# A change to a kernel

A Trainium2 kernel in Tile. Each change is traced through the code before it is run; then its result is given, and at the end why.

## The inputs

From the reference program:

~~~python
kernel_name = 'mk_gps_d2_gnn_r8_627e7e'
~~~

The reference program's inputs, by name, type and shape:

~~~text
x: float32 [1250, 512]
src: int32 [40000]
dst: int32 [40000]
edge_attr_64: float32 [40000, 64]
L0_gnn_W_l: float32 [512, 512]
L0_gnn_b_l: float32 [512]
L0_gnn_W_r: float32 [512, 512]
L0_gnn_gamma: float32 [512]
L0_gnn_beta: float32 [512]
L0_mix_W_qk: float32 [1024, 512]
L0_ffn_attn_norm_w: float32 [512]
L0_ffn_wq: float32 [512, 512]
L0_ffn_wk: float32 [512, 512]
L0_ffn_wv: float32 [512, 512]
L0_ffn_wo: float32 [512, 512]
L0_ffn_ffn_norm_w: float32 [512]
L0_ffn_router_w: float32 [512, 8]
L0_ffn_w1: float32 [8, 512, 2048]
L0_ffn_w2: float32 [8, 2048, 512]
L1_gnn_u: float32 [1, 16]
L1_gnn_W1: float32 [576, 1024]
L1_gnn_b1: float32 [1024]
L1_gnn_W2: float32 [1024, 512]
L1_gnn_b2: float32 [512]
L1_mix_w_qkv: float32 [512, 1536]
L1_mix_proj_mat: float32 [8, 64, 64]
L1_mix_w_proj: float32 [512, 512]
L1_mix_b_proj: float32 [512]
L1_ffn_router_w: float32 [512, 8]
L1_ffn_w1: float32 [8, 512, 256]
L1_ffn_b1: float32 [8, 256]
L1_ffn_w2: float32 [8, 256, 512]
L1_ffn_b2: float32 [8, 512]
~~~

## The kernel

This version passes the check below. Parts that the changes do not touch are left out, as marked.

~~~python
import contextlib
import numpy as np
import concourse.bass as bass
import concourse.tile as tile
from concourse import mybir
F32 = mybir.dt.float32
F32R = mybir.dt.float32r
F16 = mybir.dt.float16
BF16 = mybir.dt.bfloat16
I32 = mybir.dt.int32
U32 = mybir.dt.uint32
AF = mybir.ActivationFunctionType
OP = mybir.AluOpType
AX = mybir.AxisListType
PSUM = bass.MemoryType.PSUM
DRAM = bass.MemoryType.DRAM
IND = bass.IndirectOffsetOnAxis
P = 125
NT = 10
N = P * NT
D = 512
KB = D // 128
CH = ((0, 500), (500, 500), (1000, 250))
NE = 40000
EG = 80
EJ = 4
EW = 38
EH = 8
# ... lines 29 to 31 left out
BS, BT, BM = 3, 3, 1
# ... lines 33 to 39 left out
class Gps:
    def __init__(self, tc, I, out, caps0, caps1, upto=99, dump=None):
        self.tc, self.nc, self.I, self.out = tc, tc.nc, I, out
        self.caps0, self.caps1 = caps0, caps1
        self.upto, self.dump = upto, dump or {}
        self.n = 0
    def pool(self, name, bufs=1, side=None, space=None):
        kw = {} if space is None else {"space": space}
        if side is not None:
            kw["side"] = side
        if space is not DRAM:
            kw["reuse_waits"] = "tile"
        return self.tc.tile_pool(name=name, bufs=bufs, **kw)
    def nm(self, s):
        self.n += 1
        return f"{s}_{self.n}"
    def split(self, hi, lo, src, hi_eng="act", lo_eng="dve"):
        nc = self.nc
        if hi_eng == "act":
            nc.scalar.activation(hi, src, AF.Copy)
        elif hi_eng == "dve":
            nc.vector.tensor_copy(hi, src)
        else:
            nc.gpsimd.tensor_copy(hi, src)
        e = nc.vector if lo_eng == "dve" else nc.gpsimd
        e.tensor_tensor(lo, src, hi.bitcast(F32), op=OP.subtract)
# ... lines 66 to 80 left out
    def load_w(self, raw_pool, pool, src, m, tag, dma=None, lo_eng="dve", hi_eng="act", kb=KB, raw_tag="wraw"):
# ... lines 82 to 84 left out
        for k in range(kb):
            raw = raw_pool.tile([128, m], F32, tag=raw_tag, name=self.nm(raw_tag))
            (dma or nc.sync).dma_start(raw, src[:, k, :])
            self.split(hi[:, k, :], lo[:, k, :], raw, lo_eng=lo_eng, hi_eng=hi_eng)
        return hi, lo
    def mm3(self, out, terms, start=True, stop=True):
        nc = self.nc
        seq = []
        for (ah, al), (bh, bl) in terms:
            seq += [(ah, bh), (ah, bl), (al, bh)]
        for i, (a, b) in enumerate(seq):
            nc.tensor.matmul(out, a, b, start=start and i == 0, stop=stop and i == len(seq) - 1)
# ... lines 97 to 99 left out
    def emit(self):
        nc, tc = self.nc, self.tc
        with contextlib.ExitStack() as es:
# ... lines 103 to 108 left out
            for name, shape, d in (("iota", [128, EH], F32), ("tri", [P, P], BF16), ("one", [P, 128], BF16),
                                   ("caps", [128, 2, EH], F32), ("e2", [2 * EH, EH], F32), ("tok", [P, NT], F32)):
                C[name] = c.tile(shape, d, name="c" + name)
                nc.scalar.dma_start(C[name], self.I["c_" + name])
            self.rdeg = self.dram.tile([1, N], F32, name="rdeg")
            self.B = self.dram.tile([EH * N, D + 4], F32, name="B")
            self.layer0()
    def layer0(self):
        nc, tc, I = self.nc, self.tc, self.I
        keep = contextlib.ExitStack()
        with contextlib.ExitStack() as es:
            acc = self.acc = self.dram.tile([N, D], F32, name="acc")
            self.t0 = self.dram.tile([N, D], F32, name="t0d")
            with contextlib.ExitStack() as e2:
                pT = e2.enter_context(self.pool("l0t"))
                xT = self.xT = (pT.tile([128, KB, N], F32R, name="xTh"), pT.tile([128, KB, N], F32R, name="xTl"))
                right = contextlib.ExitStack()
                pN = right.enter_context(self.pool("l0n", side="right"))
                self.xN = (pN.tile([P, NT, D], F32R, name="xNh"), pN.tile([P, NT, D], F32R, name="xNl"))
                pA = right.enter_context(self.pool("l0a", side="right"))
                self.A = pA.tile([P, N * NT], F16, name="A")
                self.front(pA)
                pM = e2.enter_context(self.pool("l0m"))
                mT = (pM.tile([128, KB, N], F32R, name="mTh"), pM.tile([128, KB, N], F32R, name="mTl"))
# ... lines 133 to 136 left out
                self.edge = keep.enter_context(self.pool("edge", side="right"))
                self.at1 = es.enter_context(self.pool("at1", side="right"))
                self.prepare()
                hp = contextlib.ExitStack()
                pH = hp.enter_context(self.pool("l0h", side="right"))
                hT = pH.tile([128, KB, N], F32, name="hT")
                self.gnn0(mT, hT, Wr)
            slots = es.enter_context(self.pool("slots", bufs=12))
            U = self.pre0(hT, slots)
# ... lines 146 to 152 stand in the diff
            self.edge_general()
            self.layer1()
    def edges(self, pA, one, wk, ps):
        nc, tc, I, ident = self.nc, self.tc, self.I, self.ident
        io = self.io = pA.tile([P, P + EW * NT], F16, name="io")
        nc.scalar.dma_start(io, I["iota16"])
        ep = contextlib.ExitStack()
        tmp = ep.enter_context(self.pool("fre", side="right"))
        t = lambda s, w=P * EJ: tmp.tile([EG, w], F32, name="e" + s)
        sf, df, sh, sl, dr, ky, st = t("sf"), t("df"), t("sh"), t("sl"), t("dr"), t("ky"), t("st", 4)
        si = tmp.tile([EG, P * EJ], I32, name="si")
        di = tmp.tile([EG, P * EJ], I32, name="di")
        nc.scalar.dma_start(di, I["dst"])
        nc.scalar.dma_start(si, I["src"])
# ... lines 167 to 170 left out
        nc.vector.tensor_scalar(st[:, 0:1], st[:, 0:1], float(N - EW), None, op0=OP.min)
        nc.vector.tensor_tensor(st[:, 2:3], st[:, 1:2], st[:, 0:1], op=OP.subtract)
        nc.vector.tensor_scalar(st[:, 3:4], st[:, 0:1], float(NT), None, op0=OP.mult)
        nc.vector.tensor_scalar(dr, df, st[:, 0:1], None, op0=OP.subtract)
        nc.vector.tensor_scalar(sh, sf, 1.0 / P, -62.0 / P, op0=OP.mult, op1=OP.add)
        nc.vector.tensor_scalar(sh, sh, MAGIC, None, op0=OP.add)
        nc.vector.tensor_scalar(sh, sh, MAGIC, None, op0=OP.subtract)
        nc.vector.scalar_tensor_tensor(sl, sh, -float(P), sf, op0=OP.mult, op1=OP.add)
# ... lines 179 to 186 left out
        for v, dst in ((ky, kyT), (sl, slT), (dr, drT)):
            pt = ps.tile([P, EJ, EG], F32, tag="mm", name=self.nm("pe"))
            for j in range(EJ):
                nc.tensor.transpose(pt[:, j, :], v[:, j * P:(j + 1) * P], ident[:EG, :EG])
            nc.scalar.activation(dst, pt, AF.Copy)
        nsl = pA.tile([P, EA, EG], F32, name="nsl")
        nc.scalar.activation(nsl, slT[:, :EA, :], AF.Copy, scale=-1.0)
        nc.scalar.dma_start(self.drd, drT.rearrange("p a b -> p (a b)"))
        pb = ps.tile([1, 3, EG], F32, tag="mm", name="pb")
        for j, k in enumerate((0, 3, 2)):
            nc.tensor.transpose(pb[:, j, :], st[:, k:k + 1], ident[:EG, :EG])
        nc.vector.tensor_copy(self.baseI, pb[:, 0, :])
        nc.vector.tensor_copy(base10, pb[:, 1, :])
        nc.vector.tensor_reduce(self.span, pb[:, 2, :], AX.X, OP.max)
        ep.close()
        adds = []
        def group(g, psh):
            a = wk.tile([P, EJ, P], F16, tag="oa", bufs=4, name=self.nm("oa"))
            for j in range(EJ):
                if j < EA:
                    sq = wk.tile([P, P], F16, tag="sq", bufs=4, name=self.nm("sq"))
                    nc.scalar.activation(sq, io[:, :P], AF.Square, bias=nsl[:, j, g:g + 1])
                    nc.scalar.activation(a[:, j, :], sq, AF.Relu, scale=-1.0, bias=1.0)
# ... lines 210 to 216 left out
            with tc.issue_after(adds[-3].ins) if len(adds) > 2 else contextlib.nullcontext():
                at = nc.vector.value_load(base10[:, g:g + 1], min_val=0, max_val=(N - EW) * NT)
# ... lines 219 to 221 left out
    def front(self, pA):
        nc, tc, I = self.nc, self.tc, self.I
        A, ident, xT, xN = self.A, self.ident, self.xT, self.xN
        es = contextlib.ExitStack()
        one = es.enter_context(self.pool("fr1", bufs=1))
        wk = es.enter_context(self.pool("frw", bufs=2))
        nc.gpsimd.memset(A, 0.0)
        psm = es.enter_context(self.pool("psm", bufs=2, space=PSUM))
# ... lines 230 to 264 left out
        W = {}
# ... lines 266 to 273 left out
            k32 = wk.tile([P, D], F32, tag="k32", name=self.nm("k32"))
# ... lines 275 to 301 left out
        Q = {}
# ... lines 303 to 310 left out
            q32 = wk.tile([128, 500], F32, tag="k32", name=self.nm("q32"))[:, :n]
# ... lines 312 to 348 left out
    def neighbours(self, pA, mT):
        nc, tc, I = self.nc, self.tc, self.I
        A, xN = self.A, self.xN
        Av = A.rearrange("p (d s) -> p s d", s=NT)
        with contextlib.ExitStack() as es:
# ... lines 354 to 356 left out
            ps = es.enter_context(self.pool("psa", bufs=4, space=PSUM))
# ... lines 358 to 391 left out
    def general(self, mT, flag):
# ... lines 393 to 395 left out
        with contextlib.ExitStack() as es:
# ... lines 397 to 399 left out
            ps = es.enter_context(self.pool("psge", space=PSUM))
# ... lines 401 to 404 left out
            pb = ps.tile([P, EG], F32, tag="s", name="gpb")
# ... lines 406 to 411 left out
            W = BK * NB // NT
            acc = one.tile([P, W, NT], F32, name="gacc")
            rd = one.tile([128, W], F32, name="grd")
# ... lines 415 to 450 left out
    def gnn0(self, mT, hT, Wr):
        nc, tc, I, xT, ident = self.nc, self.tc, self.I, self.xT, self.ident
        with contextlib.ExitStack() as es:
            one = es.enter_context(self.pool("g01"))
            wk = es.enter_context(self.pool("g0w", bufs=2))
            ps = es.enter_context(self.pool("psg", bufs=6, space=PSUM))
# ... lines 457 to 484 left out
    def pre0(self, hT, slots):
        nc, tc, I, ident, acc = self.nc, self.tc, self.I, self.ident, self.acc
        U = [[slots.tile([128, 2, N], F32R, tag="s", name=f"u{k}{h}") for h in range(2)] for k in range(2)]
        with contextlib.ExitStack() as es:
            one = es.enter_context(self.pool("p01", side="right"))
            wk = es.enter_context(self.pool("p0w", bufs=2, side="right"))
            ps = es.enter_context(self.pool("psp", bufs=2, space=PSUM))
# ... lines 492 to 533 left out
        nc, I, one = self.nc, self.I, self.at1
# ... lines 535 to 543 left out
    def attention(self, U, slots):
        nc, tc, I, ident = self.nc, self.tc, self.I, self.ident
        HP, DH = 4, 64
        CW = 4 * P
        cs, pair = self.cs, self.pair
        with contextlib.ExitStack() as es:
# ... lines 550 to 554 left out
            psT = es.enter_context(self.pool("psT", bufs=BT, space=PSUM))
# ... lines 556 to 588 left out
            def scores(hp, h, i):
# ... lines 590 to 592 left out
                for c, o in enumerate(range(0, n, CW)):
                    e = min(o + CW, n)
                    w = e - o + (e - o) % 2
                    S = psS.tile([P, CW], F32, tag="S", name=self.nm("S"))
# ... lines 597 to 609 left out
                    t = wk.tile([P, CW], F32, tag="P", bufs=BP, name=self.nm("P"))
# ... lines 611 to 651 left out
            side = self.edge_sums(wk, psT)
# ... lines 653 to 662 left out
            def first(n):
# ... lines 664 to 667 left out
                if h == 0:
                    st["rs"] = [wk.tile([P, 2, DH], F32, tag="rs", bufs=3, name=self.nm("rs")) for b in range(2)]
                    st["acc"] = wk.tile([128, 2 * P], F32, tag="oa", name=self.nm("oa"))
                ps = []
# ... lines 672 to 678 left out
            for n, (hp, q, h) in enumerate(items):
# ... lines 680 to 690 left out
                if n + 1 < len(items):
                    nxt = first(n + 1)
# ... lines 693 to 702 left out
            for u in side:
                u()
            self.rt0.ranks(self.caps0, wk, psM, "m")
    def ffn0_in(self, aT, slots, wk, psM, psT, later):
        nc, I, acc = self.nc, self.I, self.acc
# ... lines 708 to 712 left out
        wo = [slots.tile([128, KB, D], F32R, tag="s", name="wo" + s) for s in "hl"]
        for k in range(KB):
            self.split(wo[0][:, k], wo[1][:, k], wraw[:, k], lo_eng="pool")
        rt = self.rt0 = Router(self, 0, I["rw0"])
        def pair(n, o):
            at = slots.tile([128, 2, KB, 2 * P], F32R, tag="s", name=self.nm("at"))
            a = aT[:, :, o * P:(o + 2) * P]
            hi = nc.scalar.activation(at[:, 0], a, AF.Copy)
            nc.gpsimd.tensor_tensor(at[:, 1], a, at.bitcast(F32)[:, 0], op=OP.subtract)
            HR = slots.tile([P, 2, 2 * D + 4], F32, tag="s", name=self.nm("H"))
            H, rows = HR[:, :, D + 4:], HR[:, :, :D + 4]
            t = slice(o * P, (o + 2) * P)
# ... lines 725 to 727 left out
            def out(k):
                pt = psT.tile([P, D], F32, tag="t", name=self.nm("wo"))
                s = slice(k * P, (k + 1) * P)
                self.mm3(pt, [((at[:, 0, hp, s], at[:, 1, hp, s]), (wo[0][:, hp], wo[1][:, hp])) for hp in range(KB)])
                h, t = H[:, k, :], slice((o + k) * P, (o + k + 1) * P)
# ... lines 733 to 735 left out
                nc.gpsimd.dma_start(acc[t, :], h, accum_op=OP.add)
# ... lines 737 to 744 left out
            later.append((n + 2, lambda: rt.turn(rows, at, psT)))
            later.append((n + 2, lambda: rt.choose(o, rows, at, wk, psM, "m")))
        return pair
    def fill(self, z, most, after):
# ... lines 749 to 751 left out
        with self.tc.issue_after(after):
            for e in range(EH):
                r = -(-most // 116)
                dst = self.B[e * N:e * N + 116 * r, :].rearrange("(p r) d -> p r d", r=r)
                nc.scalar.dma_start(dst, z.unsqueeze(1).to_broadcast([116, r, D + 4]))
    def refill(self, rows, most):
        nc = self.nc
        with self.pool("fill2") as p:
            z = p.tile([116, 4], F32, name="z2")
            nc.gpsimd.memset(z, FAR)
            for e in range(EH):
# ... lines 763 to 769 stand in the diff
        _, ers = nc.values_load_multi_w_load_instructions(rt.erI, engines=[mybir.EngineType.SP], min_val=0, max_val=EH - 1)
        with contextlib.ExitStack() as es:
            wk = es.enter_context(self.pool("mow", bufs=2))
            psY = es.enter_context(self.pool("psY", space=PSUM))
            psH = es.enter_context(self.pool("psH", bufs=2, space=PSUM))
            psT = es.enter_context(self.pool("psX", bufs=2, space=PSUM))
            def piece(src, er, f, shape, name):
                raw = wk.tile([128, fb * D], F32, tag="raw", bufs=nb + 1, name=self.nm("raw"))
                nc.sync.dma_start(raw, src[bass.ds(er * nf + f, 1)].rearrange("o p x -> (o p) x"))
                p = [wk.tile([128, fb * D], F32R, tag="w" + h, bufs=nb + 1, name=self.nm(name + h)) for h in "hl"]
                self.split(p[0], p[1], raw)
                return [q.rearrange("p (a b) -> p a b", a=shape) for q in p]
            E = {}
            def take(r):
                er, cap = ers[r], caps[r]
                d = E[r] = dict(ts=[(o, min(128, cap - o)) for o in range(0, cap, 128)], gates=[], mine=[])
                X = d["X"] = [wk.tile([128, KB, CM], F32R, tag="x" + h, bufs=nb, name=self.nm("x" + h)) for h in "hl"]
                for o, n in d["ts"]:
                    xr = wk.tile([128, D + 4], F32, tag="xr", bufs=2 * nb, name=self.nm("xr"))
                    nc.sync.dma_start(xr[:n], self.B[bass.ds(er * N + o, n), :])
                    tp = psT.tile([128, KB, 128], F32, tag="t", name=self.nm("xt"))
                    for kb in range(KB):
                        nc.tensor.transpose(tp[:, kb, :n], xr[:n, kb * 128:(kb + 1) * 128], ident[:n, :n])
                    self.split(X[0][:, :, o:o + n], X[1][:, :, o:o + n], tp[:, :, :n])
                    gt = wk.tile([128, 4], F32, tag="gt", bufs=16, name=self.nm("gt"))
                    tk = wk.tile([128, 1], I32, tag="tk", bufs=16, name=self.nm("tk"))
                    nc.vector.tensor_scalar(gt[:n, 0:1], xr[:n, D + 3:D + 4], rt.er[:n, r:r + 1], None, op0=OP.is_equal)
# ... lines 797 to 802 left out
                if bias is not None:
                    d["b"] = wk.tile([128, fb + KB], F32, tag="bt", bufs=4, name=self.nm("bt"))
                    nc.sync.dma_start(d["b"], bias[bass.ds(er, 1)].rearrange("o p x -> (o p) x"))
            def hidden(r, f):
                d, cap, X = E[r], caps[r], E[r]["X"]
                A = piece(w1, ers[r], f, KB, "w1")
                d["w2"] = d.get("w2", {})
                d["w2"][f] = piece(w2, ers[r], f, fb, "w2")
                hT = [wk.tile([128, fb, CM], F32R, tag="h" + h, name=self.nm("h" + h)) for h in "hl"]
                for b in range(fb):
                    pt = psH.tile([128, 512], F32, tag="h", name=self.nm("hp"))[:, :cap]
                    w = slice(b * 128, (b + 1) * 128)
                    self.mm3(pt, [((A[0][:, kb, w], A[1][:, kb, w]), (X[0][:, kb, :cap], X[1][:, kb, :cap])) for kb in range(KB)])
                    h32 = wk.tile([128, CM], F32, tag="h32", bufs=3, name=self.nm("h32"))[:, :cap]
                    if bias is None:
                        nc.scalar.activation(h32, pt, gelu)
                    else:
                        nc.scalar.activation(h32, pt, gelu, bias=d["b"][:, b:b + 1])
                    self.split(hT[0][:, b, :cap], hT[1][:, b, :cap], h32, hi_eng="dve")
                return hT
            def sums(r, f, hT):
                d, cap = E[r], caps[r]
                if f == 0:
                    d["Y"] = [psY.tile([128, 512], F32, tag=f"y{m}", name=self.nm("y")) for m in range(KB)]
                Bw = d["w2"].pop(f)
                for m in range(KB):
                    w = slice(m * 128, (m + 1) * 128)
                    self.mm3(d["Y"][m][:, :cap], [((Bw[0][:, b, w], Bw[1][:, b, w]), (hT[0][:, b, :cap], hT[1][:, b, :cap]))
                                                  for b in range(fb)], start=f == 0, stop=f == nf - 1)
                if f == nf - 1:
                    y32 = d["y"] = wk.tile([128, KB, CM], F32, tag="y32", bufs=nb - 1, name=self.nm("y32"))
                    for m in range(KB):
                        if bias is not None:
                            nc.scalar.activation(y32[:, m, :cap], d["Y"][m][:, :cap], AF.Identity, bias=d["b"][:, fb + m:fb + m + 1])
                        elif m % 2:
                            nc.vector.tensor_copy(y32[:, m, :cap], d["Y"][m][:, :cap])
                        else:
                            nc.scalar.activation(y32[:, m, :cap], d["Y"][m][:, :cap], AF.Copy)
            def give(r):
                d = E.pop(r)
                for (o, n), (gt, tk) in zip(d["ts"], d["gates"]):
                    tp = psT.tile([128, D], F32, tag="t", name=self.nm("yt"))
# ... lines 845 to 847 left out
                    nc.scalar.activation(yr[:n], tp[:n], AF.Copy, scale=gt[:n, 3:4])
                    s = nc.gpsimd.indirect_dma_start(out=dst, out_offset=IND(ap=tk[:n, 0:1], axis=0), in_=yr[:n], in_offset=None,
                                                     bounds_check=N - 1, oob_is_err=False, compute_op=OP.add)
                    for q in d["mine"]:
                        tc.declare_no_dep(s.ins, q.ins, reason="an expert has a token once")
                    d["mine"].append(s)
            steps = [(r, f) for r in range(EH) for f in range(nf)]
            ahead = 1 if nf > 1 else 2
            for r in range(ahead):
                take(r)
            hs = hidden(*steps[0])
            for k, (r, f) in enumerate(steps):
                if f == max(nf - 3, 0) and r + ahead < EH:
                    take(r + ahead)
# ... lines 862 to 867 stand in the diff
            give(EH - 1)
        self.overflow(rt, caps, w1, w2, nf, fb, gelu, dst, bias)
    def overflow(self, rt, caps, w1, w2, nf, fb, gelu, dst, bias):
        nc, tc, C, ident = self.nc, self.tc, self.C, self.ident
        rv = nc.values_load(rt.flag, min_val=0, max_val=1)
        K = -(-(N - min(caps)) // P)
        with contextlib.ExitStack() as es:
            es.enter_context(tc.If(rv > 0))
            one = es.enter_context(self.pool("ov1"))
            wk = es.enter_context(self.pool("ovw", bufs=2))
            ps = es.enter_context(self.pool("psov", bufs=2, space=PSUM))
# ... lines 879 to 881 left out
            nc.vector.tensor_tensor(r1, rt.rank.unsqueeze(2).to_broadcast(B3), iota.unsqueeze(1).to_broadcast(B3), op=OP.is_equal)
            nc.vector.tensor_tensor(r1, r1, C["caps"][:, rt.k, :].unsqueeze(1).to_broadcast(B3), op=OP.mult)
# ... lines 884 to 888 left out
            nc.vector.tensor_scalar(last, rt.cnt, -float(P), 0.0, op0=OP.add, op1=OP.max)
            for k in range(K):
                nc.vector.tensor_scalar(want[:, :, k], ce, float(P * k), None, op0=OP.add)
                nc.vector.tensor_tensor(at[:, :, k], want[:, :, k], last, op=OP.min)
                nc.vector.tensor_tensor(on[:, :, k], want[:, :, k], rt.cnt, op=OP.is_lt)
# ... lines 894 to 897 left out
            with tc.For_i(0, EH * K, K) as ek:
                e = ek // K
                if bias is not None:
                    bt = one.tile([128, fb + KB], F32, name="ovbt")
                    nc.sync.dma_start(bt, bias[bass.ds(e, 1)].rearrange("o p x -> (o p) x"))
                ef = one.tile([P, 1], F32, name="ovef")
                nc.vector.tensor_copy(ef, iota[:P, bass.ds(e, 1)])
                with tc.For_i(0, K, 1) as k:
                    with tc.If(load(onI, ek + k, mybir.ALL_ENGINES, 1) > 0):
                        pos = load(atI, ek + k, [mybir.EngineType.SP], N - P)
                        row = one.tile([P, D + 4], F32, name="ovrow")
                        nc.sync.dma_start(row, self.B[bass.ds(e * N + pos, P), :])
# ... lines 910 to 914 left out
                        if rt.k:
# ... lines 916 to 924 left out
                        tp = ps.tile([128, KB, P], F32, tag="t", name="ovt")
# ... lines 926 to 928 left out
                        pt = ps.tile([P, D], F32, tag="y", name="ovyp")
                        y = one.tile([128, KB, P], F32, name="ovyt")
                        for f in range(nf):
                            A, Bw = wk.tile([128, KB, fb * 128], F32, name="ovA"), wk.tile([128, fb, D], F32, name="ovB")
                            nc.sync.dma_start(flat(A), w1[bass.ds(e * nf + f, 1)].rearrange("o p x -> (o p) x"))
                            nc.sync.dma_start(flat(Bw), w2[bass.ds(e * nf + f, 1)].rearrange("o p x -> (o p) x"))
                            h = wk.tile([128, fb, P], F32, name="ovh")
                            for q in range(fb):
                                ph = ps.tile([128, P], F32, tag="h", name="ovhp")
# ... lines 938 to 943 left out
                            for mb in range(KB):
                                py = ps.tile([128, P], F32, tag="h", name="ovpy")
                                for q in range(fb):
                                    nc.tensor.matmul(py, Bw[:, q, mb * 128:(mb + 1) * 128], h[:, q, :], start=q == 0, stop=q == fb - 1)
                                if f:
                                    nc.vector.tensor_tensor(y[:, mb, :], y[:, mb, :], py, op=OP.add)
                                elif bias is None:
                                    nc.vector.tensor_copy(y[:, mb, :], py)
                                else:
                                    nc.scalar.activation(y[:, mb, :], py, AF.Identity, bias=bt[:, fb + mb:fb + mb + 1])
# ... lines 954 to 957 left out
                        nc.gpsimd.indirect_dma_start(out=dst, out_offset=IND(ap=tk[:, 0:1], axis=0), in_=yr, in_offset=None,
                                                     bounds_check=N - 1, oob_is_err=False, compute_op=OP.add)
    def edge_sums(self, wk, ps):
        nc, tc, I = self.nc, self.tc, self.I
        sT = self.sT = self.edge.tile([64, N], F32, name="sT")
# ... lines 963 to 970 left out
        def group(g):
            with tc.high_priority(-LATER):
                e = wk.tile([P, EJ, 64], F32, tag="er", bufs=3, name=self.nm("er"))
                nc.sync.dma_start(e.rearrange("p a b -> p (a b)"), I["ea"][g // 4][:, (g % 4) * EJ * 64:(g % 4 + 1) * EJ * 64])
                pt = ps.tile([64, EW], F32, tag="t", name=self.nm("ep"))
# ... lines 976 to 980 left out
                with tc.issue_after(adds[-3].ins) if len(adds) > 2 else contextlib.nullcontext():
                    at = nc.vector.value_load(self.baseI[:, g:g + 1], min_val=0, max_val=N - EW)
# ... lines 983 to 985 left out
    def edge_general(self):
        nc, tc, I, sT = self.nc, self.tc, self.I, self.sT
        rv = nc.values_load(self.eflag, min_val=0, max_val=1)
        with contextlib.ExitStack() as es:
# ... lines 990 to 992 left out
            ps = es.enter_context(self.pool("psgg", bufs=2, space=PSUM))
# ... lines 994 to 998 left out
            pb = ps.tile([P, EG], F32, tag="b", name="egpb")
            nc.tensor.matmul(pb, ones, bf, start=True, stop=True)
            da = one.tile([P, EG // 4, 4, EJ], F32, name="egda")
            for j in range(EJ):
                nc.vector.tensor_tensor(da[:, :, :, j], self.drT[:, j, :].rearrange("p (a b) -> p a b", b=4),
                                        pb.rearrange("p (a b) -> p a b", b=4), op=OP.add)
            io = one.tile([P, 250], F32, name="egio")
            nc.sync.dma_start(io, I["iota250"])
            with tc.For_i(0, EG // 4, 1) as g:
                e = wk.tile([P, 16, 64], F32, name="ege")
                nc.sync.dma_start(e.rearrange("p a b -> p (a b)"), I["ea"][bass.ds(g, 1)].rearrange("o p x -> (o p) x"))
                dc = wk.tile([P, 1, 16], F32, name="egdc")
                nc.vector.tensor_copy(dc, da[:, bass.ds(g, 1), :, :].rearrange("p o a b -> p o (a b)"))
                for b in range(5):
                    dr = wk.tile([P, 16], F32, name="egdr")
                    nc.vector.tensor_scalar(dr, dc[:, 0, :], float(250 * b), None, op0=OP.subtract)
                    pt = ps.tile([64, 250], F32, tag="e", name="egp")
                    for j in range(16):
                        oh = wk.tile([P, 250], F32, name="egoh")
                        nc.vector.tensor_scalar(oh, io, dr[:, j:j + 1], None, op0=OP.is_equal)
# ... lines 1019 to 1029 stand in the diff
            pst = es.enter_context(self.pool("l1t", bufs=2, space=PSUM))
            kvp = contextlib.ExitStack()
            psk = kvp.enter_context(self.pool("l1k", space=PSUM))
# ... lines 1033 to 1044 stand in the diff
                        self.split(a[:, k % per, o:o + D], b[:, k % per, o:o + D], r)
# ... lines 1046 to 1076 stand in the diff
            nc.sync.dma_start(br, I["b2"].to_broadcast([P, D]))
            nc.sync.dma_start(b2, I["bp"].to_broadcast([P, D]))
            nc.gpsimd.tensor_tensor(br, br, b2, op=OP.add)
            xs = {}
            mv = big.tile([P, NT, 2], F32, name="mv1")
            b1 = big.tile([128, 8], F32, name="b1")
            nc.sync.dma_start(b1, I["b1"])
            for o in range(0, NT, 2):
                for i in range(o, o + 2):
                    xs[i] = wk.tile([P, D], F32, tag="xs", bufs=4, name=n_("xs"))
                    nc.sync.dma_start(xs[i], acc[i * P:(i + 1) * P, :])
                    s6 = wk.tile([P, 6], F32, tag="s6", name=n_("s6"))
# ... lines 1089 to 1091 left out
                for i in range(o, o + 2):
                    t = slice(i * P, (i + 1) * P)
                    xn = wk.tile([P, D + 4], F32, tag="row", name=n_("xn"))[:, :D]
                    nc.vector.tensor_scalar(xn, xs[i], mv[:, i, 0:1], rs[:, i - o:i - o + 1], op0=OP.subtract, op1=OP.mult)
                    pt = pst.tile([128, KB, P], F32, tag="t", name=n_("xt"))
                    for kb in range(KB):
                        nc.tensor.transpose(pt[:, kb, :], xn[:, kb * 128:(kb + 1) * 128], ident[:P, :P])
                    self.split(xT[0][:, :, t], xT[1][:, :, t], pt)
                    nc.gpsimd.tensor_tensor(xn, xn, br, op=OP.add)
                    nc.gpsimd.tensor_tensor(xs[i], xs[i], xn, op=OP.add)
                    nc.scalar.dma_start(acc[t, :], xs[i])
            def elu(out, s, shape):
                e = wk.tile(shape, F32, tag="e1", name=n_("e1"))
# ... lines 1105 to 1109 left out
            for i in range(NT):
                t = slice(i * P, (i + 1) * P)
                xt = [(xT[0][:, kb, t], xT[1][:, kb, t]) for kb in range(KB)]
                pk = psm.tile([P, D], F32, tag="m", name=n_("pk"))
                self.mm3(pk, list(zip(xt, wkp)))
                k32 = wk.tile([P, D], F32, tag="k32", name=n_("k32"))
                elu(k32, pk, [P, D])
                sk, sv = slot([P, 2, D]), slot([P, 2, KB, PW])
                kk, vv = [sk[:, k, :] for k in range(2)], [sv[:, k] for k in range(2)]
                self.split(kk[0], kk[1], k32)
                pv = psm.tile([P, KB, 128], F32, tag="m", name=n_("pv"))
                self.mm3(pv.rearrange("p a b -> p (a b)"), list(zip(xt, wv)))
                nc.gpsimd.memset(vv[0].bitcast(F32)[:, :, 128:], 1.0)
                nc.gpsimd.memset(vv[1].bitcast(F32)[:, :, 128:], 0.0)
                self.split(vv[0][:, :, :128], vv[1][:, :, :128], pv)
                for p in range(KB):
                    c = slice(p * 128, (p + 1) * 128)
                    self.mm3(KV[p // 2][:, p % 2, :], [((kk[0][:, c], kk[1][:, c]), (vv[0][:, p, :], vv[1][:, p, :]))],
                             start=i == 0 and p % 2 == 0, stop=i == NT - 1 and p % 2 == 1)
            kvb = [big.tile([128, KB, PW], F32R, name="kvb" + s) for s in "hl"]
            for k in range(2):
                nc.gpsimd.memset(kvb[k].bitcast(F32), 0.0)
            for p in range(KB):
                for h in range(2):
                    r = slice(h * 64, (h + 1) * 64)
                    for c in (r, slice(128 + h, 129 + h)):
# ... lines 1136 to 1154 stand in the diff
                for i in range(o // P, (o + n) // P):
                    t = slice(i * P - o, (i + 1) * P - o)
                    pt = psm.tile([P, D], F32, tag="m", name=n_("y1"))
                    self.mm3(pt, [((h1[0][m // 4][:, m % 4, t], h1[1][m // 4][:, m % 4, t]), W2[m]) for m in range(8)])
                    r = wk.tile([P, D], F32, tag="xs", bufs=4, name=n_("xs"))
# ... lines 1160 to 1166 stand in the diff
            Q, O, R = {}, {}, {}
            def feature(c, m):
                o, n = CH[c]
                if m == 0:
                    Q[c] = [slot([128, KB, 500]) for k in range(2)]
                w = slice(m * 128, (m + 1) * 128)
                pt = psm.tile([128, 500], F32, tag="m", name=n_("qp"))[:, :n]
                self.mm3(pt, [((wqp[kb][0][:, w], wqp[kb][1][:, w]), (xT[0][:, kb, o:o + n], xT[1][:, kb, o:o + n]))
                              for kb in range(KB)])
                q32 = wk.tile([128, 500], F32, tag="k32", name=n_("q32"))[:, :n]
                elu(q32, pt, [128, n])
                self.split(Q[c][0][:, m, :n], Q[c][1][:, m, :n], q32)
# ... lines 1179 to 1185 stand in the diff
                        self.mm3(pt[:, p % 2, :], [((q[0][:, p, t], q[1][:, p, t]), (kvb[0][:, p, :], kvb[1][:, p, :]))])
                    z = wk.tile([P, 2, 2], F32, tag="z", name=n_("z"))
                    nc.vector.reciprocal(z, pt[:, :, 128:])
                    nc.vector.tensor_tensor(o32[:, 4 * k:4 * k + 4, :].rearrange("p (a b) c -> p a b c", b=2),
                                            pt[:, :, :128].rearrange("p a (b c) -> p a b c", b=2),
                                            z.unsqueeze(3).to_broadcast([P, 2, 2, 64]), op=OP.mult)
            def project(i):
                pt = pst.tile([128, KB, P], F32, tag="t", name=n_("ot"))
                of = O.pop(i).rearrange("p a b -> p (a b)")
                for kb in range(KB):
                    nc.tensor.transpose(pt[:, kb, :], of[:, kb * 128:(kb + 1) * 128], ident[:P, :P])
                so = slot([128, 2, KB, P])
                self.split(so[:, 0], so[:, 1], pt)
                pt = psm.tile([P, D], F32, tag="m", name=n_("pp"))
                self.mm3(pt, [((so[:, 0, kb, :], so[:, 1, kb, :]), wp[kb]) for kb in range(KB)])
                x3 = xs[i] = wk.tile([P, D], F32, tag="xs", bufs=4, name=n_("xs"))
                nc.sync.dma_start(x3, acc[i * P:(i + 1) * P, :])
# ... lines 1203 to 1206 left out
                s6 = wk.tile([P, 6], F32, tag="s6", name=n_("s6"))
                nc.vector.bn_stats(s6, x3)
                if i % 2 == 0:
                    R[i] = wk.tile([P, 2, 2], F32, tag="mv2", name=n_("mv2"))
                nc.vector.bn_aggr(R[i - i % 2][:, i % 2, :], s6)
            def norm(b):
                mv2 = R.pop(b)
                rs = self.rsqrt(wk, mv2[:, :, 1], 1.0, 1e-5, 2)
                rows, uT = slot([P, 2, D + 4], F32), slot([128, 2, KB, 2 * P])
                for i in (b, b + 1):
                    nc.vector.tensor_scalar(rows[:, i - b, :D], xs[i], mv2[:, i - b, 0:1], rs[:, i - b:i - b + 1], op0=OP.subtract,
                                            op1=OP.mult)
                rt.turn(rows, uT, pst)
                rt.choose(b, rows, uT, wk, psm, "m")
# ... lines 1221 to 1233 left out
            rt.ranks(self.caps1, wk, psm, "m")
        self.moe(rt, self.caps1, I["moe1w1"], I["moe1w2"], 1, 2, AF.Gelu_apprx_tanh, self.out, bias=I["moe1b"])
class Router:
    def __init__(self, g, k, rw):
        nc, c, name = g.nc, g.const, f"r{k}"
        self.g, self.k = g, k
        t = lambda s, shape, d=F32: c.tile(shape, d, tag="rt" + s, name=name + s)
        self.w = t("w", [128, KB, 2 * EH], F32R)
        raw = t("raw", [128, KB, EH])
        nc.sync.dma_start(raw, rw)
        g.split(self.w[:, :, :EH], self.w[:, :, EH:], raw)
        self.acc = [t(f"acc{k}", [P, EH], BF16) for k in range(2)]
        nc.vector.memset(self.acc[0], 0.0)
# ... lines 1247 to 1252 left out
    def turn(self, rows, uT, psT):
        g, nc = self.g, self.g.nc
        for k in range(2):
            tp = psT.tile([128, KB, P], F32, tag="t", name=g.nm("rtp"))
# ... lines 1257 to 1263 left out
        for kb in range(KB):
# ... lines 1265 to 1276 left out
        ix, gt, at, ri = t("ix", [P, 2, 2]), t("gt", [P, 2, 2]), t("at", [P, 2, 2]), t("ri", [P, 2, 2], I32)
# ... lines 1278 to 1294 left out
        nc.vector.scalar_tensor_tensor(ri, ix, float(N), at, op0=OP.mult, op1=OP.add)
# ... lines 1296 to 1311 left out
    def ranks(self, caps, wk, ps1, pg="o"):
# ... lines 1313 to 1332 left out
        nc.vector.tensor_tensor(cr, cr, C["caps"][:, self.k, :], op=OP.is_gt)
# ... lines 1334 to 1337 left out
def layout(inputs):
# ... lines 1339 to 1365 left out
    w1 = f["L1_gnn_W1"]
# ... lines 1367 to 1391 left out
def kernel(**inputs):
# ... lines 1393 to 1396 left out
    I = {k: nc.dram_tensor("in_" + k, a.shape, mybir.dt.from_np(a.dtype), kind="ExternalInput").ap() for k, a in arrays.items()}
# ... lines 1398 to 1402 left out
~~~

## The check

Each version is built for the chip and then run in the instruction-level simulator with its race detector on. The run must end, and the outputs must be finite and agree with the reference within bounds. A version can fail by a data race, a semaphore race, a deadlock, NaN or inf, wrong values, a read of memory that it has not written, or a refusal by the build. The simulator fills memory that was never written with NaN and refuses most reads of bytes that still belong to an earlier tile. Tile gives a tile its slot at its first write; tiles of one tag take their slots in the order in which the code first writes them, while other ready work may be reordered; a deadlock over slots is found when the kernel is built.

## Change 1, to the kernel above

~~~diff
--- before.py
+++ after.py
@@ -146,7 +146,15 @@
             hp.close()
             self.attention(U, slots)
         with keep:
-            self.moe(self.rt0, self.caps0, I["moe0w1"], I["moe0w2"], 4, 4, AF.Gelu, self.acc[:, :])
+            early = keep.enter_context(self.pool("early"))
+            self.pbs = [early.tile([128, KB, 128], F32R, name="pb" + s) for s in "hl"]
+            wkp = [early.tile([128, KB, D], F32R, name="wkp" + s) for s in "hl"]
+            self.wkt, self.wkp = wkp, [(wkp[0][:, kb, :], wkp[1][:, kb, :]) for kb in range(KB)]
+            def side(wk, ps):
+                self.features(wk)
+                t = lambda s, m, d: lambda: wk.tile([128, m, D], d, tag="fo" + s, bufs=2, name=self.nm("fo" + s))
+                self.fold(I["l1k"], wkp, ps, "t", lambda: t("r", 1, F32)()[:, 0, :], t("s", 2, F32R))
+            self.moe(self.rt0, self.caps0, I["moe0w1"], I["moe0w2"], 4, 4, AF.Gelu, self.acc[:, :], side=side)
             if "x2" in self.dump:
                 nc.sync.dma_start(self.dump["x2"], self.acc)
             self.refill(self.B, max(self.caps1))
@@ -763,7 +771,7 @@
                 r = -(-most // 116)
                 dst = self.B[e * N:e * N + 116 * r, D:].rearrange("(p r) d -> p r d", r=r)
                 nc.scalar.dma_start(dst, z.unsqueeze(1).to_broadcast([116, r, 4]))
-    def moe(self, rt, caps, w1, w2, nf, fb, gelu, dst, bias=None):
+    def moe(self, rt, caps, w1, w2, nf, fb, gelu, dst, bias=None, side=None):
         nc, tc, ident = self.nc, self.tc, self.ident
         CM = max(caps)
         nb = 2 if nf > 1 else 3
@@ -862,6 +870,8 @@
                 cur = hs
                 if k + 1 < len(steps):
                     hs = hidden(*steps[k + 1])
+                if side and k == 0:
+                    side(wk, psT)
                 sums(r, f, cur)
                 if f == 0 and r:
                     give(r - 1)
@@ -1019,11 +1029,30 @@
                         nc.tensor.matmul(pt, e[:, j, :], oh, start=j == 0, stop=j == 15)
                     w = sT[:, b * 250:(b + 1) * 250]
                     nc.vector.tensor_tensor(w, w, pt, op=OP.add)
+    def features(self, wk):
+        nc, pbs = self.nc, self.pbs
+        pb = wk.tile([128, KB, 128], F32, tag="pb", bufs=1, name="pb")
+        nc.gpsimd.memset(pb, 0.0)
+        for h in range(2):
+            nc.sync.dma_start(pb[h * 64:(h + 1) * 64, :, h * 64:(h + 1) * 64], self.I["proj"][h])
+        self.split(pbs[0], pbs[1], pb)
+    def fold(self, src, out, ps, tag, raw, parts):
+        nc, pbs = self.nc, self.pbs
+        for p in range(KB):
+            r, w = raw(), parts()
+            nc.sync.dma_start(r, src[:, p, :])
+            w = [w[:, k, :] for k in range(2)]
+            self.split(w[0], w[1], r, lo_eng="pool")
+            pt = ps.tile([128, KB, 128], F32, tag=tag, name=self.nm("fo"))
+            for kb in range(KB):
+                c = slice(kb * 128, (kb + 1) * 128)
+                self.mm3(pt[:, kb, :], [((w[0][:, c], w[1][:, c]), (pbs[0][:, p, :], pbs[1][:, p, :]))])
+            self.split(out[0][:, :, p * 128:(p + 1) * 128], out[1][:, :, p * 128:(p + 1) * 128], pt)
     def layer1(self):
         nc, tc, I, ident, acc = self.nc, self.tc, self.I, self.ident, self.acc
         with contextlib.ExitStack() as es:
             big = es.enter_context(self.pool("l1"))
-            sl = es.enter_context(self.pool("l1s", bufs=13))
+            sl = es.enter_context(self.pool("l1s", bufs=11))
             self.big = big
             wk = es.enter_context(self.pool("l1w", bufs=2))
             psm = es.enter_context(self.pool("l1m", bufs=4, space=PSUM))
@@ -1033,12 +1062,12 @@
             n_ = self.nm
             slot = lambda shape, d=F32R: sl.tile(shape, d, tag="s", name=n_("s"))
             raw = lambda: wk.tile([128, D], F32, tag="raw", name=n_("raw"))
-            def weight(src, kb, m):
+            def weight(src, kb, m, first=None):
                 per = 2048 // m
                 hi, lo = [], []
                 for k in range(kb):
                     if k % per == 0:
-                        a, b = slot([128, per, m]), slot([128, per, m])
+                        a, b = first if first and k == 0 else (slot([128, per, m]), slot([128, per, m]))
                     for o in range(0, m, D):
                         r = raw()
                         nc.sync.dma_start(r, src[:, k, o:o + D])
@@ -1046,31 +1075,16 @@
                     hi.append(a[:, k % per, :])
                     lo.append(b[:, k % per, :])
                 return list(zip(hi, lo))
-            pb = big.tile([128, KB, 128], F32, name="pb")
-            nc.gpsimd.memset(pb, 0.0)
-            for h in range(2):
-                nc.sync.dma_start(pb[h * 64:(h + 1) * 64, :, h * 64:(h + 1) * 64], I["proj"][h])
-            pbs = [big.tile([128, KB, 128], F32R, name="pb" + s) for s in "hl"]
-            self.split(pbs[0], pbs[1], pb)
-            def fold(src):
-                w = weight(src, KB, D)
-                out = [slot([128, KB, D]) for k in range(2)]
-                for kb in range(KB):
-                    pt = psm.tile([128, KB, 128], F32, tag="m", name=n_("fo"))
-                    c = slice(kb * 128, (kb + 1) * 128)
-                    for p in range(KB):
-                        self.mm3(pt[:, p, :], [((w[p][0][:, c], w[p][1][:, c]), (pbs[0][:, p, :], pbs[1][:, p, :]))])
-                    v = pt.rearrange("p a b -> p (a b)")
-                    self.split(out[0][:, kb, :], out[1][:, kb, :], v)
-                return [(out[0][:, kb, :], out[1][:, kb, :]) for kb in range(KB)]
-            wkp = fold(I["l1k"])
+            wkp = self.wkp
             wv = weight(I["l1v"], KB, D)
-            S = [big.tile([64, N], F32R, name="S" + s) for s in "hl"]
+            W1e = big.tile([128, 1024], F32R, name="W1e")
+            S = [big.tile([n, N], F32R, name=f"S{n}") for n in (128, 64)]
             for o, n in CH:
                 rd = wk.tile([64, 500], F32, tag="xs", bufs=4, name=n_("rd"))[:, :n]
                 nc.sync.dma_start(rd, self.rdeg[:, o:o + n].to_broadcast([64, n]))
                 nc.vector.tensor_tensor(rd, self.sT[:, o:o + n], rd, op=OP.mult)
-                self.split(S[0][:, o:o + n], S[1][:, o:o + n], rd)
+                self.split(S[0][:64, o:o + n], S[1][:, o:o + n], rd)
+                nc.scalar.activation(S[0][64:, o:o + n], rd, AF.Copy)
             xT = [big.tile([128, KB, N], F32R, name="x1T" + s) for s in "hl"]
             br = big.tile([P, D], F32, name="br")
             b2 = wk.tile([P, D + 4], F32, tag="row", name="b2r")[:, :D]
@@ -1136,19 +1150,22 @@
                         self.split(kvb[0][r, p, c], kvb[1][r, p, c], KV[p // 2][r, p % 2, c])
             kvp.close()
             W1 = weight(I["w1"], KB, 1024)
-            W1e = slot([64, 2, 1024])
             for k in range(2):
-                r, c = raw()[:64], slice(k * D, (k + 1) * D)
-                nc.sync.dma_start(r, I["w1e"][:, 0, c])
-                self.split(W1e[:, 0, c], W1e[:, 1, c], r)
-            W2 = weight(I["w2"], 8, D)
+                r, c = raw(), slice(k * D, (k + 1) * D)
+                for a in range(0, 128, 64):
+                    nc.sync.dma_start(r[a:a + 64], I["w1e"][:, 0, c])
+                nc.scalar.activation(W1e[:, c], r, AF.Copy)
+                nc.vector.tensor_tensor(W1e[64:, c], r[64:], W1e.bitcast(F32)[64:, c], op=OP.subtract)
+            W2 = weight(I["w2"], 8, D, self.wkt)
             for o, n in CH:
                 h1 = [[slot([128, KB, 500]) for k in range(2)] for s in range(2)]
                 for m in range(8):
                     w = slice(m * 128, (m + 1) * 128)
                     pt = psm.tile([128, 500], F32, tag="m", name=n_("h1"))[:, :n]
                     self.mm3(pt, [((W1[kb][0][:, w], W1[kb][1][:, w]), (xT[0][:, kb, o:o + n], xT[1][:, kb, o:o + n]))
-                                  for kb in range(KB)] + [((W1e[:, 0, w], W1e[:, 1, w]), (S[0][:, o:o + n], S[1][:, o:o + n]))])
+                                  for kb in range(KB)], stop=False)
+                    nc.tensor.matmul(pt, W1e[:, w], S[0][:, o:o + n], start=False, stop=False)
+                    nc.tensor.matmul(pt, W1e[:64, w], S[1][:, o:o + n], start=False, stop=True)
                     h32 = wk.tile([128, 500], F32, tag="k32", name=n_("h32"))[:, :n]
                     nc.scalar.activation(h32, pt, AF.Relu, bias=b1[:, m:m + 1])
                     self.split(h1[0][m // 4][:, m % 4, :n], h1[1][m // 4][:, m % 4, :n], h32, hi_eng="dve")
@@ -1160,7 +1177,8 @@
                     nc.sync.dma_start(r, acc[i * P:(i + 1) * P, :])
                     nc.vector.tensor_tensor(r, pt, r, op=OP.add)
                     nc.scalar.dma_start(acc[i * P:(i + 1) * P, :], r)
-            wqp = fold(I["l1q"])
+            self.fold(I["l1q"], self.wkt, psm, "m", raw, lambda: slot([128, 2, D]))
+            wqp = wkp
             wp = weight(I["wp"], KB, D)
             rt = self.rt1 = Router(self, 1, I["rw1"])
             psq = es.enter_context(self.pool("l1q", bufs=2, space=PSUM))
@@ -1179,7 +1197,7 @@
             def values(i):
                 c = i // 4
                 q, t = Q[c], slice((i % 4) * P, (i % 4 + 1) * P)
-                o32 = O[i] = wk.tile([P, 8, 64], F32, tag="o32", bufs=3, name=n_("o32"))
+                o32 = O[i] = wk.tile([P, 8, 64], F32, tag="o32", bufs=2, name=n_("o32"))
                 for k in range(2):
                     pt = psq.tile([P, 2, PW], F32, tag="o", name=n_("on"))
                     for p in (2 * k, 2 * k + 1):
~~~

### Trace

1. The diff in order.
 - layer0: pool `early` (left, bufs 1) in `keep`, holding two `pbs` tiles [128,4,128] and two `wkp` tiles [128,4,512]. A `side` callback goes to `moe`.
 - moe: parameter `side`, called once at `k == 0` with `wk` and `psT`.
 - `features`, `fold`: new methods, with tags `pb`, `for`, `fos` in `wk` and PSUM tag `t`; later tag `m`.
 - layer1: pool `l1s` goes from 13 to 11 bufs; `weight` gains `first`.
 - The old fold and `pb`/`pbs` are removed; `W1e` [128,1024] moves into `big`; `S` becomes a 128-row and a 64-row tile.
 - W1e load, W2 into `self.wkt`, h1 matmuls split in three calls.
 - Fold of `l1q` into `self.wkt`; tag `o32` goes from 3 to 2 bufs.

2. Pool lifetimes. Does `early` still exist when layer1 reads it? `self.layer1()` follows `self.edge_general()` in layer0, at the indentation of the `with keep:` body, so `early` closes after the second moe. `es` has closed its `slots` and `at1` pools before `with keep`, so `early` opens on the left with only older pools below it, and every later pool nests inside. This closes.

3. Python of the callback. `t("s", 2, F32R)` returns a function giving [128,2,512]; `t("r", 1, F32)()[:, 0, :]` is [128,512]. In `fold`, `r, w = raw(), parts()`, then `w = [w[:, k, :] for k in range(2)]`: hi and lo of [128,512]. `src[:, p, :]` is [128,512]. `I`, `wkp`, `KB` are bound. `pbs` is written by `features` before `fold` reads it. Shapes agree.

4. Is the folded matrix the same? Old: `out[:, kb, p*128+b]` was `w[p][:, c_kb].T @ pbs[p]`. New, trip p=0: load row block 0, four mm3 groups kb=0..3 into `pt[:, kb, :]`, then copy to `out[:, :, 0:128]`. Trip p=3 fills columns 384 to 511. The element at (row, kb, p*128+b) is the same product, so the whole of `out` is covered after four trips. `self.wkp` is a list of (hi[:,kb,:], lo[:,kb,:]), the form that `zip(xt, wkp)` needs.

5. PSUM in the fold. `pt` is 4*128*4 = 2048 bytes, one bank. Each kb opens with start and so clears the bits of the bank. Does that spoil an earlier kb? The Trainium skill's PSUM page says that `first_mm` clears bits and not data, and each group of three is finished before the next starts, so no open partial sum is overwritten. The read of `pt` by ACT and DVE is ordered by Tile's tracking of the tile. The subtract takes one PSUM input and one SBUF input, which is legal for VectorE. The Pool subtract on `w` touches SBUF only.

6. PSUM totals and slots in moe0. psY has four tags, psH one tag with two buffers, psX one tag with two buffers: 8 banks, unchanged, since fold uses tag `t`. Can the fold wedge tag `t`? With nf=4, `ahead` is 1: take(0), hidden 0, hidden 1, then the four fold tiles, then sums(0,0). take(1) comes at k=1. The fold tiles need the weight DMA, `pbs` and two `fos`/`for` slots, all freed by the fold's own earlier trips. Nothing there waits on a later tile. No cycle.

7. Space in moe0. Growth is 2*2+2*8 = 20 KiB for `early` and 2+4+8 = 14 KiB in `wk`. The total depends on `CM`, which is not printed. Known: raw 24 KiB, w 48 KiB, xr about 8 KiB, and x, h, h32, y32 together 64+64+12+16 = 156 bytes per unit of CM. Twice N over 8 experts averages about 312 tokens; a CM of 464 would give about 71 KiB. With the growth that is near 185 KiB, plus small tiles, against about 208. No overflow is shown.

8. Space in layer1. `early` +20480 B. `l1s` −2*8192 = −16384. `big`: −2048 (`pb`), −4096 (`pbs`), +4096 (`W1e`). `S` is unchanged at 5000 B per tile, since columns and not rows cost bytes. `o32` −2048. Sum: 20480−16384−2048−2048 = 0. The layer needs exactly what it did.

9. Slot counts with 11. K/V loop: wv 2 plus 2 per trip; `wkp` costs none. FFN: W1 has per=2, so 4 slots; W2 takes `first` at k=0 and 2 slots at k=4; h1 takes 4. That is 10 of 11, where the old count was 4+1+4+4 = 13 of 13. The second chunk's h1 waits for y1 matmuls that precede it in tag `m`, so it is freed. After the FFN the old fold output held 2 of 13; now it holds 0 of 11, so `wp`, Q, so, rows and uT have the same number left. The fold's own [128,2,512] slots are released per p.

10. Reuse of `wkt`. W2's split writes `a[:, k % per, ...]` for k=0..3, shape [128,4,512], a fit. The writes follow the `pk` matmuls in code and Tile records the write-after-read. `fold(I["l1q"], self.wkt, ...)` overwrites after the last y1 matmul read `W2[0..3]`. `wqp = wkp` then names the new content. W2 has no later reader. The order holds.

11. The stacked edge term. `W1e` rows 0–63 are hi. Rows 64–127 are first hi, then `r[64:] - W1e[64:]`. Both inputs start at partition 64, so the VectorE quadrant hazard does not apply; the in-place subtract is elementwise on the same addresses. `r` is filled on both halves by the two DMAs. `S[0]` holds hi of S in both halves; `S[1]` holds lo. First matmul: hi·hi + lo·hi over K=128. Second: `W1e[:64]` with `S[1]`, hi·lo over K=64, both from partition 0. These are the old three products. `stop=False` then leaves the group open, and only the last matmul stops.

12. ACT reads `rd` at partition 0 and writes `S[0][64:]`. Does that break a rule? The output starts at a quadrant boundary with 64 rows, and input and output carry separate start addresses. The VectorE two-input hazard concerns inputs only, and this is a one-input ScalarE copy. The operand pattern itself is legal, and the destination is fully written over CH.

13. `o32` with 2 bufs. The driving loop (1221–1233) is left out. If values(i+2) precedes project(i), its first write waits on the transposes of project(i). Those use tag `t`, and ready work may pass the blocked one, so a cycle would need a further link that the printed lines do not show. Open but weak.

14. Weighing. The arithmetic is equivalent, every moved read has a writer, layer1 space balances to the byte and the slot counts fall with the slots. The riskiest new access is the overwriting of `wkt` by W2 and then by the second fold, closed by the recorded reads of `pk` and y1. Remaining risk: moe0 space and the unseen `o32` schedule. A pass is forecast.

Verdict before the run: it passes the check (chance of passing: 82 in 100).

### Result

The version passed the check.

## Why change 1 passed

A near version deadlocked:

~~~text
DeadlockException: Deadlock detected!
Tile xs_3538_21789 (needed by I-21790, InstDMACopy from kernel.py::1172) is waiting for a slot of tag 'xs' of pool 'l1w' (bufs=4); all of that tag's slots are held by xs_3510_21509, xs_3512_21538, xs_3514_21567, xs_3516_21596.
Tile raw_3575_22142 (needed by I-22144, InstDMACopy from kernel.py::1043) is waiting for a slot of tag 'raw' of pool 'l1w' (bufs=2); all of that tag's slots are held by raw_3569_22102, raw_3572_22122.
[cut]
~~~

From that version to this one (the hunks that bear on the fault; 3 others are left out):

~~~diff
--- before.py
+++ after.py
@@ -1063,10 +1063,10 @@
             slot = lambda shape, d=F32R: sl.tile(shape, d, tag="s", name=n_("s"))
             raw = lambda: wk.tile([128, D], F32, tag="raw", name=n_("raw"))
-            def weight(src, kb, m):
+            def weight(src, kb, m, first=None):
                 per = 2048 // m
                 hi, lo = [], []
                 for k in range(kb):
                     if k % per == 0:
-                        a, b = slot([128, per, m]), slot([128, per, m])
+                        a, b = first if first and k == 0 else (slot([128, per, m]), slot([128, per, m]))
                     for o in range(0, m, D):
                         r = raw()
@@ -1149,10 +1151,11 @@
             kvp.close()
             W1 = weight(I["w1"], KB, 1024)
-            W1e = slot([64, 2, 1024])
             for k in range(2):
-                r, c = raw()[:64], slice(k * D, (k + 1) * D)
-                nc.sync.dma_start(r, I["w1e"][:, 0, c])
-                self.split(W1e[:, 0, c], W1e[:, 1, c], r)
-            W2 = weight(I["w2"], 8, D)
+                r, c = raw(), slice(k * D, (k + 1) * D)
+                for a in range(0, 128, 64):
+                    nc.sync.dma_start(r[a:a + 64], I["w1e"][:, 0, c])
+                nc.scalar.activation(W1e[:, c], r, AF.Copy)
+                nc.vector.tensor_tensor(W1e[64:, c], r[64:], W1e.bitcast(F32)[64:, c], op=OP.subtract)
+            W2 = weight(I["w2"], 8, D, self.wkt)
             for o, n in CH:
                 h1 = [[slot([128, KB, 500]) for k in range(2)] for s in range(2)]
~~~

The place most likely to break is tag `s` of pool `l1s`, now with 11 slots. In the FFN, `W1` lives through all chunks (4 slots: `per` is 2, four k, hi and lo). `W2` needs 4 at `per` = 4, and h1 needs 4 per chunk. The line that keeps it right is `W2 = weight(I["w2"], 8, D, self.wkt)`: with `first`, k=0 to 3 go into `self.wkt`, so `W2` takes 2 slots and the sum is 4+2+4 = 10.

The near version, by the hunks shown, which leave the pool's `bufs` alone, also had 11 slots but kept `W1e = slot([64, 2, 1024])` and `W2 = weight(I["w2"], 8, D)`: 4+1+4+4 = 13. Only two h1 tiles of the first chunk get a slot. Its y1 matmuls therefore cannot finish.

The message fits. By the name counter, xs_3510, 3512, 3514 and 3516 are the first chunk's four `r` tiles, and xs_3538 is the second chunk's first. The two raws held are the first two of the `l1q` fold, whose splits likely wait for `s` slots. The message shown does not list tag `s`, as it is cut. By the count, `first` alone reaches 11 of 11, while moving `W1e` alone leaves 12 (neither run). The rule comes from the code's counts and the message.

On a chip. No chip run of this version is shown, and a pass in the simulator leaves that open.

The trace in hindsight. The forecast was right. Step 9 decided it: "That is 10 of 11, where the old count was 4+1+4+4 = 13 of 13". Recounted, both hold, and 13 against 11 is the near version's deadlock. Step 10 closed the reuse of `wkt` in the right order. Step 8's balance recounts to 20480−16384−2048−2048 = 0.



Step 7 used a guessed `CM` of 464 and step 13 rested on the left-out driving loop. The result settles, for the build and simulator, that moe0 fits and that two `o32` buffers do not lock.

To carry over. When a pool loses buffers, count the tiles of its tag that are live together at the fullest phase, including every weight held across the loop, and check that the change moves enough of them elsewhere.
